# A change to a kernel

A Trainium2 kernel in raw Bass. Each change is traced through the code before it is run; then its result is given, and at the end why.

## The inputs

From the reference program:

~~~python
kernel_name = 'mk_conv_preact_d1_conv_nchw512_015b0d'
_drawn_inputs = setup_inputs
def setup_inputs(seed: int = 0):
    np.random.seed(seed)
    _w = jnp.asarray
    def _rec_inputs():
        import jax
        import jax.numpy as jnp
        _gk = jax.random.key(seed)
        x = -0.0001732 + 1 * jax.random.normal(jax.random.fold_in(_gk, 1), (4, 512, 48, 48), jnp.float32)
        return x
    x = _rec_inputs()
    def _L0_conv_setup():
        import jax, jax.numpy as jnp
        import numpy as np
        HEADS = 8
        key = jax.random.key(seed)
        ks = jax.random.split(key, 6)
        b, c, w, h = (4, 512, 48, 48)
        qc, vc = (512, 512)
        s = 1.0 / np.sqrt(c)
        return {'x': jax.random.normal(ks[0], (b, c, w, h), dtype=jnp.float32), 'Wq': jax.random.normal(ks[1], (qc, c), dtype=jnp.float32) * s, 'Wk': jax.random.normal(ks[2], (qc, c), dtype=jnp.float32) * s, 'Wv': jax.random.normal(ks[3], (vc, c), dtype=jnp.float32) * s, 'Wsc': jax.random.normal(ks[4], (vc, c), dtype=jnp.float32) * s, 'gamma': jax.random.normal(ks[5], (1, vc, 1, 1), dtype=jnp.float32)}
    _L0_conv_all = _L0_conv_setup()
    _L0_conv_in = {k: v for k, v in _L0_conv_all.items() if k in ('Wq', 'Wk', 'Wv', 'Wsc', 'gamma', )}
    del _L0_conv_all
    return {
        "x": x,
        "L0_conv_Wq": _L0_conv_in["Wq"],
        "L0_conv_Wk": _L0_conv_in["Wk"],
        "L0_conv_Wv": _L0_conv_in["Wv"],
        "L0_conv_Wsc": _L0_conv_in["Wsc"],
        "L0_conv_gamma": _L0_conv_in["gamma"],
    }
def setup_inputs(seed=0):
    import zlib
    import numpy as np
    out = dict(_drawn_inputs(seed))
    spreads = {}
    factors = {}
    for name, (base, spread) in spreads.items():
        noise = np.random.default_rng([zlib.crc32(name.encode()), seed]).standard_normal(out[name].shape)
        drawn = base * np.exp(spread * noise) if base else spread * noise
        out[name] = jnp.asarray(drawn.astype(out[name].dtype))
    for name, factor in factors.items():
        out[name] = (out[name] * factor).astype(out[name].dtype)
    return out
~~~

## The kernel

This version passes the check below. Parts that the changes do not touch are left out, as marked.

~~~python
from contextlib import ExitStack
import concourse.bass as bass
from concourse import mybir
F32 = mybir.dt.float32
F16 = mybir.dt.float16
BF16 = mybir.dt.bfloat16
ALU = mybir.AluOpType
ACT = mybir.ActivationFunctionType
AX = mybir.AxisListType
P = 128
BATCH, C, N = 4, 512, 48 * 48
HEADS = 8
D = C // HEADS
CT = C // P
BLOCKS = HEADS // 2
CH = 384
NCH = N // CH
QT = CH // P
MT = N // P
V1 = 2 * D + 1
# ... lines 21 to 27 stand in the diff
QS = 8.0
# ... lines 29 to 38 stand in the diff
        def sb(name, shape, dt):
            return ctx.enter_context(nc.sbuf_tensor(name, shape, dt))
        def sem(name):
            return ctx.enter_context(nc.semaphore(name))
        QK = sb("QK", [P, 2, 2, 4, N], F16)
        QH, KH, QB, KB = (QK[:, :, :, i, :] for i in range(4))
        V = sb("V", [P, MT, HEADS * V1], F16)
        xh = sb("xh", [P, CT, N], F16)
        xl = sb("xl", [P, CT, N], F16)
        WT = sb("WT", [P, 4, 2, CT, C], F16)
        PE32 = sb("PE32", [P, PB, PAIR], F32)
        PLO = sb("PLO", [P, PB, PAIR], F16)
        xr = sb("xr", [P, N], F32)
        gx = sb("gx", [P, CT, CH], F32)
        attn = sb("attn", [P, N], F32)
        Oe = sb("Oe", [P, 2, QT, V1], F32)
        gam = sb("gam", [P, C], F32)
        identf = sb("identf", [P, P], F32)
        identh = sb("identh", [P, P], F16)
# ... lines 58 to 61 left out
        c16 = sb("c16", [P, 4 * MT], F16)
        cT = sb("cT", [4 * MT, P], F16)
        rc = sb("rc", [P, 2, QT, 1], F32)
        stat = sb("stat", [P, CT, NCH * 6], F32)
        mv = sb("mv", [P, CT, 2], F32)
        gn = sb("gn", [P, 11, CT], F32)
        gn_mean, gn_dev, gn_sq, gn_var, gn_ve, gn_root, gn_r, gn_a, gn_b, gn_rstd, gn_bias = (
            gn[:, i, :] for i in range(11))
# ... lines 70 to 77 stand in the diff
        s_wld = sem("s_wld")
        s_gam = sem("s_gam")
        s_d = sem("s_d")
        s_hi = sem("s_hi")
        s_dfree = sem("s_dfree")
        s_score = sem("s_score")
# ... lines 84 to 87 left out
        s_mx = sem("s_mx")
        s_mxf = sem("s_mxf")
        s_oe = sem("s_oe")
        s_rc = sem("s_rc")
        s_pool = sem("s_pool")
        s_post = sem("s_post")
        s_cc = sem("s_cc")
        s_ct = sem("s_ct")
# ... lines 96 to 101 stand in the diff
        s_gh = sem("s_gh")
        s_gno = sem("s_gno")
        s_rstd = sem("s_rstd")
        s_gv = sem("s_gv")
        s_mark = sem("s_mark")
        s_phase = sem("s_phase")
        s_gn0 = sem("s_gn0")
        s_gn = sem("s_gn")
        s_gs = sem("s_gs")
        s_ld = [sem(f"s_ld{i}") for i in range(3)]
        s_add = sem("s_add")
        s_st = [sem(f"s_st{i}") for i in range(3)]
        block = ctx.enter_context(nc.Block())
        class At:
# ... lines 116 to 122 stand in the diff
                self.gn = self.gn + b
                self.ring = self.ring + b * (BLOCKS + 4)
                self.qk = self.qk + b * BLOCKS
                self.mxblk = self.mxblk + b * BLOCKS
# ... lines 127 to 143 stand in the diff
                    inside = "" if last else ("", "stats", "norm", "")[j]
                    do.attend(at, b, j, following, inside)
# ... lines 146 to 150 left out
                    if inside == "stats":
                        do.root(at)
# ... lines 153 to 161 stand in the diff
                a = At()
                a.d, a.hi, a.blk, a.gs, a.gn = at.d, at.hi, at.blk, at.gs, at.gn
                a.ring, a.qk, a.mxblk = at.ring, at.qk, at.mxblk
                return a.goto_body(b)
# ... lines 166 to 171 stand in the diff
                chunk(c, False)
# ... lines 173 to 178 stand in the diff
                if inside == "norm":
                    at.gn += 1
        @block.sync
        def _(sp):
            class Do(Phases):
                def weights(self, at):
                    for i, w in enumerate((wq, wk, wv, wsc)):
                        dst = wnat[i // 2][:, (i % 2) * CT * C:(i % 2 + 1) * CT * C]
# ... lines 187 to 235 stand in the diff
                            for h in range(2):
                                hp = slice(h * D, (h + 1) * D)
                                for lane, to, parts in ((0, 0, slice(1, 3)),
                                                        (0, 2, slice(1, 4, 2)),
# ... lines 240 to 250 stand in the diff
                    sp.wait_ge(s_ct, at.mxblk)
                    for h in range(2):
                        for r in range(2):
# ... lines 254 to 263 stand in the diff
                        self.stats(at, b + 1)
# ... lines 265 to 279 left out
        def _(pe):
            def claim(at, exps=True):
                if exps and not (isinstance(at.blk, int) and at.blk == 0):
                    pe.wait_ge(s_exp, exps_before(at))
                pe.wait_ge(s_dfree, at.d)
                pe.sem_inc(s_phase, 1)
            def three(dst, terms):
                n = 0
                for lhs, rhs in terms:
                    last = pe.matmul(dst, lhs, rhs, start=n == 0, stop=n == len(terms) - 1)
                    n += 1
                return last
            PARTS3 = [(0, 0), (0, 1), (1, 0)]
            xp = (xh, xl)
            class Do(Phases):
                def weights(self, at):
                    pe.wait_ge(s_const, 5)
                    pe.wait_ge(s_wld, 64)
                    for w in range(4):
                        wn = wnat[w // 2][:, (w % 2) * CT * C:(w % 2 + 1) * CT * C].rearrange(
                            "p (t c) -> p t c", t=CT)
                        for t in range(CT):
                            n = w * CT + t
                            if n >= 2:
                                pe.wait_ge(s_dfree, n - 1)
                            for o in range(CT):
                                last = pe.transpose(SL[n % 2][:, 0, o * P:(o + 1) * P],
                                                    wn[:, o, t * P:(t + 1) * P], identf[:, :])
# ... lines 308 to 314 stand in the diff
                    pe.wait_ge(s_gv, 3 * at.gs - 2)
                    pe.matmul(SL[0][:, 0, 0:CT], gmat[:, :], mv[:, :, 0], start=True, stop=True).then_inc(s_d, 1)
# ... lines 317 to 389 stand in the diff
                        pe.wait_ge(s_pack[u], PACK * (NCH // 2) * at.qk)
                    pe.wait_ge(s_crow, 64 * at.mxblk)
                    claim(at, exps=False)
                    def weigh(q, kk, first=False):
# ... lines 394 to 408 left out
                        last.then_inc(s_pfree, 1)
                    def chunk(c, first):
# ... lines 411 to 421 stand in the diff
                                                 QB[0:D + 2, par, h, bass.ds(c * CH, CH)],
                                                 start=False, stop=True)
                            last.then_inc(s_score, 1)
                            if k >= 2:
                                weigh(q, k - 2, first)
                            elif not first:
                                weigh(q - 1, MT + k - 2)
# ... lines 429 to 450 left out
        def _(act):
            class Do(Phases):
                def weights(self, at):
                    for n in range(U_W):
                        act.wait_ge(s_d, n + 1)
                        act.activation(WT[:, n // CT, 0, n % CT, :], SL[n % 2][:, 0, :], ACT.Copy,
# ... lines 457 to 463 stand in the diff
                    act.activation(gn_root, gn_ve, ACT.Sqrt).then_inc(s_gs, 1)
# ... lines 465 to 517 stand in the diff
                        act.activation(Oe[:, :, :, :],
                                       OB[:, :, 0:QT * OW].rearrange("p h (i x) -> p h i x", x=OW)[:, :, :, 0:V1],
                                       ACT.Copy).then_inc(s_oe, 1)
                    def chunk(c, first):
                        q = at.blk * NCH + c
                        for k in range(MT):
                            if k == 2 and not first:
                                evacuate(q - 1)
                            act.wait_ge(s_score, q * MT + k + 1)
                            if not (first and k < PB):
                                act.wait_ge(s_pfree, q * MT + k - PB + 1)
                            act.activation(PE32[:, k % PB, :].rearrange("p (h n) -> p h n", h=2),
                                           SL[k % 2][:, :, 0:CH], ACT.Exp, scale=1.0 / SS).then_inc(s_exp, 1)
                            if k == 6 and inside == "norm":
                                self.norm_piece(at.gn, c)
# ... lines 533 to 541 left out
        @block.vector
# ... lines 543 to 549 stand in the diff
                    for n in range(U_W):
                        dve.wait_ge(s_hi, n + 1)
                        nc.vector.scalar_tensor_tensor(
                            out=WT[:, n // CT, 1, n % CT, :], in0=SL[n % 2][:, 0, :], scalar=WS,
# ... lines 554 to 571 stand in the diff
                    def link(ins):
# ... lines 573 to 575 left out
                    dve.wait_ge(s_gst, NCH * at.gs)
# ... lines 577 to 594 left out
                    nc.vector.tensor_scalar(gn_bias, gn_b, -1.0, None, ALU.mult).then_inc(s_rstd, 1)
# ... lines 596 to 652 stand in the diff
                    nc.vector.tensor_scalar(c16[:, 0:2 * MT], cmx[:, :], -1.0 / ONE, None, ALU.mult).then_inc(s_cc, 1)
                    dve.wait_ge(s_cc, n + 2)
                    nc.vector.scalar_tensor_tensor(out=c16[:, 2 * MT:], in0=cmx[:, :], scalar=-1.0 / ONE,
# ... lines 656 to 668 stand in the diff
                        nc.vector.tensor_tensor(
                            PLO[:, k % PB, 0:SHARE], PE32[:, k % PB, 0:SHARE],
                            PE32[:, k % PB, 0:SHARE].bitcast(BF16)[:, 1:2 * SHARE:2],
                            ALU.subtract).then_inc(s_rest, 1)
                    def chunk(c, first):
# ... lines 674 to 680 stand in the diff
                                split(q - 1, MT - 1)
                            if k == 4 and not first:
                                invert(q - 1)
                            if k == 9 and inside == "stats":
                                self.stats_piece(at.gs, c)
# ... lines 686 to 706 left out
        def _(pool):
            class Do(Phases):
                def weights(self, at):
# ... lines 710 to 715 stand in the diff
                        nc.gpsimd.affine_select(out=m[:, :], in_=m[:, :], compare_op=ALU.not_equal, fill=1.0,
# ... lines 717 to 723 left out
                    nc.gpsimd.affine_select(out=g, in_=g, compare_op=ALU.is_ge, fill=0.0, base=GROUP - 1,
                                            pattern=[[GROUP, P // GROUP], [0, GROUP]], channel_multiplier=-1
# ... lines 726 to 732 stand in the diff
                def norm_piece(self, g, c):
                    pool.wait_ge(s_gh, NCH * g + c + 1)
# ... lines 735 to 760 stand in the diff
                        step = 4 + 2 * q
                        sums = Oe[:, :, :, 0:D]
                        pool.wait_ge(s_oe, q + 1)
                        nc.gpsimd.tensor_tensor(sums, sums, Oe[:, :, :, D:2 * D], ALU.add).then_inc(s_pool, 1)
# ... lines 765 to 774 left out
                    def chunk(c, first):
                        q = at.blk * NCH + c
                        for k in range(MT):
                            pool.wait_ge(s_exp, q * MT + k + 1)
                            nc.gpsimd.tensor_tensor(
                                PLO[:, k % PB, SHARE:], PE32[:, k % PB, SHARE:],
                                PE32[:, k % PB, SHARE:].bitcast(BF16)[:, 1:2 * (PAIR - SHARE):2],
                                ALU.subtract).then_inc(s_restp, 1)
                            if k == 8 and not first:
                                weigh_by(q - 1, c - 1)
                            if k == 14 and inside == "norm":
                                self.norm_piece(at.gn, c)
# ... lines 787 to 814 left out
~~~

## The check

Each version is built for the chip and then run in the instruction-level simulator with its race detector on. The run must end, and the outputs must be finite and agree with the reference within bounds. A version can fail by a data race, a semaphore race, a deadlock, NaN or inf, wrong values, a read of memory that it has not written, or a refusal by the build. The simulator fills memory that was never written with NaN and refuses most reads of bytes that still belong to an earlier tile. The race detector takes semaphore waits and drains, with what follows from them, as order. Queue order serves between TensorE's matmuls and transposes, except in the row-tile case below; on another engine it does not order a compute instruction's write after an earlier compute instruction's read, whatever the distance. It also counts as data races, when nothing orders them, two engines on one PSUM bank and 32-partition quadrant, reads included; two matmuls from different row tiles of one tiling mode into one bank and quadrant; and two Pool instructions in which different Q7 cores both read or both write the same 16 partitions, the cores being counted from each operand's start partition. A wait on an engine's compute instruction covers its earlier compute instructions. Most reads of SBUF or PSUM bytes last written under another tensor's name are refused, padding included.

## Change 1, to the kernel above

~~~diff
--- before.py
+++ after.py
@@ -21,7 +21,7 @@
 OW = V1 + 1
 PB = 3
 PAIR = 2 * CH
-PARTS = N // PAIR
+PARTS = N // CH
 GROUP = C // 32
 EPS = 1e-5
 WS = 64.0
@@ -29,10 +29,13 @@
 ONE = 256.0
 SS = QS * QS
 UNITS = NCH * MT
+TOPS = 2 * UNITS
 PACK = 6 * 16
-SHARE = 512
+SHARE = 384
 G4 = CT * CH
-U_W, U_GN, U_SC, U_V, U_QK, U_SHIFT, U_FIN = 4 * CT, 2, CT * 3, MT, NCH, 1, 3
+U_W, U_GN, U_SC, U_V, U_QK, U_FIN = 4 * CT, 2, CT * 3, MT, NCH, 3
+OPEN_TOPS = (range(0, 7), range(7, 14), range(14, 21), range(21, 29), range(29, 36))
+Q_PARTS = ((0, 1), (1, NCH // 2))
 def build(nc, x, wq, wk, wv, wsc, gamma, out):
     ctx = ExitStack()
     with ctx:
@@ -70,8 +73,9 @@
         SL = [ctx.enter_context(nc.psum_tensor(f"SL{i}", [P, 2, 512], F32)) for i in range(2)]
         MX = ctx.enter_context(nc.psum_tensor("MX", [P, 2, 512], F32))
         OB = ctx.enter_context(nc.psum_tensor("OB", [P, 2, 512], F32))
-        stage = PE32[:, :, :].rearrange("p a n -> p (a n)")[:, 0:2 * PAIR].bitcast(F16).rearrange(
+        stage = gx[:, :, :].rearrange("p t n -> p (t n)").bitcast(F16).rearrange(
             "p (s a n) -> p s a n", s=2, a=4)
+        gx3 = (gx[:, :, :], *(t[:, 0:G4].rearrange("p (t n) -> p t n", t=CT) for t in (xr, attn)))
         wnat = [t[:, :, :].rearrange("p t n -> p (t n)").bitcast(F32) for t in (xh, xl)]
         xrc = xr[:, :].rearrange("p (s n) -> p s n", s=3)
         s_const = sem("s_const")
@@ -96,6 +100,9 @@
         s_crow = sem("s_crow")
         s_pack = [sem(f"s_pack{i}") for i in range(2)]
         s_qk = sem("s_qk")
+        s_sh = sem("s_sh")
+        s_g0 = [sem(f"s_g0{i}") for i in range(3)]
+        s_gl = sem("s_gl")
         s_gx = sem("s_gx")
         s_gst = sem("s_gst")
         s_gt = sem("s_gt")
@@ -116,7 +123,7 @@
             def __init__(self):
                 self.d = self.hi = self.blk = self.gs = self.gn = self.ring = self.qk = self.mxblk = 0
             def goto_body(self, b):
-                self.d = self.d + b * (U_GN + U_SC + U_V + BLOCKS * (U_QK + U_SHIFT + U_FIN))
+                self.d = self.d + b * (U_GN + U_SC + U_V + BLOCKS * (U_QK + U_FIN))
                 self.hi = self.hi + b * (U_V + BLOCKS * U_QK)
                 self.blk = self.blk + b * BLOCKS
                 self.gs = self.gs + b
@@ -127,17 +134,17 @@
                 return self
         def program(eng, do):
             at = At()
-            do.stats(at)
+            do.open_stats(at)
             do.weights(at)
             do.root(at)
-            do.norm(at)
-            do.shortcut(at, 0)
-            do.values(at)
-            do.qk(at, 0)
-            do.maxima(at)
+            do.open_norm(at)
+            do.qk(at, 0, 0)
+            do.qk(at, 0, 1)
+            do.opening(at)
             do.shift_parts(at)
-            do.qk(at, 1)
+            do.qk(at, 1, 0)
             do.shift(at, 0)
+            do.qk(at, 1, 1)
             def body(b, at, last):
                 for j in range(BLOCKS):
                     following = not last or j + 1 < BLOCKS
@@ -153,9 +160,11 @@
                     if j == BLOCKS - 1 and not last:
                         do.values(at)
                     if not last or j + 2 < BLOCKS:
-                        do.qk(at, (j + 2) % BLOCKS)
+                        do.qk(at, (j + 2) % BLOCKS, 0)
                     if following:
                         do.shift(at, (j + 1) % 2)
+                    if not last or j + 2 < BLOCKS:
+                        do.qk(at, (j + 2) % BLOCKS, 1)
                     if inside != "norm":
                         do.finish(at, b, j)
             def placed(b):
@@ -166,6 +175,13 @@
             with eng.Fori(0, BATCH - 1) as b:
                 body(b, placed(b), False)
             body(BATCH - 1, placed(BATCH - 1), True)
+        def pairs(eng, part, chunks):
+            lo, hi = Q_PARTS[part]
+            if hi - lo == 1:
+                chunks(lo, 0)
+            else:
+                with eng.Fori(lo, hi) as a:
+                    chunks(a, lo)
         def attend_chunks(eng, chunk):
             chunk(0, True)
             with eng.Fori(1, NCH) as c:
@@ -173,6 +189,16 @@
         def exps_before(at):
             return at.blk * UNITS
         class Phases:
+            def qk_done(self, at, part):
+                lo, hi = Q_PARTS[part]
+                at.d += 2 * (hi - lo)
+                at.hi += 2 * (hi - lo)
+                at.qk += part
+            def opened(self, at):
+                at.d += U_SC + U_V
+                at.hi += U_V
+                at.ring += CT
+                at.mxblk += 1
             def inside(self, at, inside):
                 if inside == "stats":
                     at.gs += 1
@@ -187,49 +213,73 @@
                         sp.dma_start(dst.rearrange("p (t c) -> p t c", t=CT),
                                      w.rearrange("(t p) c -> p t c", p=P)).then_inc(s_wld, 16)
                     sp.dma_start(gam[:, :], gamma.partition_broadcast(P)).then_inc(s_gam, 16)
-                def pieces(self, b, g, done, before):
-                    if not (isinstance(before[1], int) and before[1] == 0):
-                        sp.wait_ge(*before)
+                def pieces(self, b, done, before):
                     rows = x[bass.ds(b * C, C), :].rearrange("(t p) n -> p t n", p=P)
-                    def chunk(c, first):
-                        if not first:
-                            sp.wait_ge(done, NCH * g + c)
+                    with sp.Fori(0, NCH) as c:
+                        sp.wait_ge(done, before + c)
                         sp.dma_start(gx[:, :, :], rows[:, :, bass.ds(c * CH, CH)]).then_inc(s_gx, 16)
-                    attend_chunks(sp, chunk)
-                def stats(self, at, b=0):
-                    self.pieces(b, at.gs, s_gst, (s_gno, NCH * at.gs))
+                def open_stats(self, at):
+                    rows = x[0:C, :].rearrange("(t p) n -> p t n", p=P)
+                    for c in range(NCH):
+                        if c >= 3:
+                            sp.wait_ge(s_gst, c - 2)
+                        sp.dma_start(gx3[c % 3], rows[:, :, c * CH:(c + 1) * CH]).then_inc(s_g0[c % 3], 16)
                     at.gs += 1
+                def open_norm(self, at):
+                    rows = x[0:C, :].rearrange("(t p) n -> p t n", p=P)
+                    for c in range(NCH):
+                        if c < 3:
+                            sp.wait_ge(s_gst, NCH - 2 + c)
+                        else:
+                            sp.wait_ge(s_gl, c - 2)
+                        sp.dma_start(gx3[c % 3], rows[:, :, c * CH:(c + 1) * CH]).then_inc(s_g0[c % 3], 16)
+                    at.gn += 1
+                def stage_packed(self, at):
+                    for u in range(2):
+                        sp.wait_ge(s_pack[u], PACK * (NCH // 2) * at.qk)
+                def stats(self, at, b):
+                    self.stage_packed(at)
+                    self.pieces(b, s_gst, NCH * at.gs)
+                    at.gs += 1
+                def norm(self, at, b):
+                    self.stage_packed(at)
+                    self.pieces(b, s_gno, NCH * (at.gn - 1) + 1)
+                    at.gn += 1
                 def root(self, at):
                     at.d += U_GN
-                def norm(self, at, b=0):
-                    self.pieces(b, at.gn, s_gno, (s_gst, NCH * (at.gn + 1)))
-                    at.gn += 1
                 def piece(self, at, n):
                     if isinstance(at.ring, int) and at.ring + n // 3 == 0:
                         return
                     sp.wait_ge(s_st[n % 3], 16 * (at.ring + n // 3))
                 def shortcut(self, at, b):
+                    xv, ov = (t[bass.ds(b * C, C), :].rearrange("(a r p) n -> p a r n", p=P, r=2)
+                              for t in (x, out))
                     def load(n):
                         self.piece(at, n)
-                        sp.dma_start(xrc[:, n % 3, :], x[bass.ds(b * C + (n // 3) * P, P),
-                                     (n % 3) * PAIR:(n % 3 + 1) * PAIR]).then_inc(s_ld[n % 3], 16)
+                        sp.dma_start(xrc[:, n % 3, :].rearrange("p (r n) -> p r n", r=2),
+                                     xv[:, n % 2, :, n // 2 * CH:(n // 2 + 1) * CH]).then_inc(s_ld[n % 3], 16)
                     for n in range(3):
                         load(n)
                     for n in range(U_SC):
                         sp.wait_ge(s_add, 3 * at.ring + n + 1)
-                        sp.dma_start(out[bass.ds(b * C + (n // 3) * P, P),
-                                     (n % 3) * PAIR:(n % 3 + 1) * PAIR], xrc[:, n % 3, :]
+                        sp.dma_start(ov[:, n % 2, :, n // 2 * CH:(n // 2 + 1) * CH],
+                                     xrc[:, n % 3, :].rearrange("p (r n) -> p r n", r=2)
                                      ).then_inc(s_st[n % 3], 16)
                         if n + 3 < U_SC:
                             load(n + 3)
                     at.ring += CT
                     at.d += U_SC
+                def opening(self, at):
+                    ring = at.ring
+                    self.shortcut(at, 0)
+                    at.ring, at.d = ring, at.d - U_SC
+                    self.opened(at)
                 def values(self, at):
                     at.d += U_V
                     at.hi += U_V
-                def qk(self, at, j):
+                def qk(self, at, j, part):
                     par = j % 2
-                    with sp.Fori(0, NCH // 2) as a:
+                    def chunks(a, lo):
                         for u in range(2):
                             q0 = a * PAIR + u * CH
                             sp.wait_ge(s_qk, at.qk * NCH + a * 2 + u + 1)
@@ -240,11 +290,8 @@
                                                         (D, 0, slice(0, 3, 2))):
                                     sp.dma_start(QK[lane:lane + D, par, h, to:to + 2, bass.ds(q0, CH)],
                                                  stage[hp, u, parts, :]).then_inc(s_pack[u], 16)
-                    at.qk += 1
-                    at.d += U_QK
-                    at.hi += U_QK
-                def maxima(self, at):
-                    at.mxblk += 1
+                    pairs(sp, part, chunks)
+                    self.qk_done(at, part)
                 def shift_parts(self, at):
                     pass
                 def shift(self, at, par):
@@ -254,10 +301,10 @@
                             row = (2 * r + h) * MT
                             sp.dma_start(QB[D + r:D + r + 1, par, h, :].rearrange("o (a n) -> o a n", n=P),
                                          cT[row:row + MT, :]).then_inc(s_crow, 16)
-                    at.d += U_SHIFT
                 def attend(self, at, b, j, following, inside):
+                    for s in range(3):
+                        sp.wait_ge(s_st[s], 16 * at.ring)
                     for n in range(3):
-                        self.piece(at, n)
                         sp.dma_start(xrc[:, n, :], out[bass.ds(b * C + j * P, P), n * PAIR:(n + 1) * PAIR]
                                      ).then_inc(s_ld[n], 16)
                     if inside == "stats":
@@ -308,7 +355,7 @@
                             last.then_inc(s_d, 1)
                     at.d += U_W
                     at.hi += U_W
-                def stats(self, at):
+                def open_stats(self, at):
                     at.gs += 1
                 def root(self, at):
                     claim(at)
@@ -317,73 +364,78 @@
                     pe.wait_ge(s_gv, 3 * at.gs - 1)
                     pe.matmul(SL[1][:, 0, 0:CT], gmat[:, :], gn_var, start=True, stop=True).then_inc(s_d, 1)
                     at.d += U_GN
-                def norm(self, at):
+                def open_norm(self, at):
                     at.gn += 1
+                def sum_shortcut(self, at, d, c, n):
+                    pe.wait_ge(s_dfree, d - 1)
+                    for u in range(2):
+                        o0 = (2 * n + u) * P
+                        last = three(SL[n][:, u, 0:CH], [
+                            (WT[:, 3, wp, t, o0:o0 + P], xp[p][:, t, bass.ds(c * CH, CH)])
+                            for t in range(CT) for wp, p in PARTS3])
+                    last.then_inc(s_d, 1)
+                def sum_values(self, at, d, m, u):
+                    pe.wait_ge(s_dfree, d - 1)
+                    three(OB[:, u, :], [
+                        (xp[p][:, t, bass.ds(m * P, P)], WT[:, 2, wp, t, :])
+                        for t in range(CT) for wp, p in PARTS3]).then_inc(s_d, 1)
                 def shortcut(self, at, b):
-                    pe.wait_ge(s_gno, NCH * at.gn)
+                    pe.wait_ge(s_gno, NCH * (at.gn - 1) + 1)
                     claim(at)
-                    with pe.Fori(0, CT // 2) as a:
-                        for n in range(6):
-                            pe.wait_ge(s_dfree, at.d + a * 6 + n - 1)
-                            for u in range(2):
-                                q0 = (n % 3) * PAIR + u * CH
-                                last = three(SL[n % 2][:, u, 0:CH], [
-                                    (WT[:, 3, wp, t, bass.ds(a * 2 * P + (n // 3) * P, P)],
-                                     xp[p][:, t, q0:q0 + CH]) for t in range(CT) for wp, p in PARTS3])
-                            last.then_inc(s_d, 1)
+                    with pe.Fori(0, NCH) as c:
+                        for n in range(2):
+                            self.sum_shortcut(at, at.d + 2 * c + n, c, n)
                     at.ring += CT
                     at.d += U_SC
                 def values(self, at):
                     claim(at)
                     with pe.Fori(0, MT // 2) as a:
                         for u in range(2):
-                            pe.wait_ge(s_dfree, at.d + a * 2 + u - 1)
-                            three(SL[u][:, 0, :], [
-                                (xp[p][:, t, bass.ds(a * 2 * P + u * P, P)], WT[:, 2, wp, t, :])
-                                for t in range(CT) for wp, p in PARTS3]).then_inc(s_d, 1)
+                            self.sum_values(at, at.d + a * 2 + u, a * 2 + u, u)
                     at.d += U_V
                     at.hi += U_V
-                def qk(self, at, j):
+                def opening(self, at):
+                    for u in range(2):
+                        pe.wait_ge(s_pack[u], PACK * (NCH // 2) * at.qk)
                     claim(at)
-                    with pe.Fori(0, NCH // 2) as a:
+                    def chunk(c, first):
+                        for n in range(5):
+                            for k in OPEN_TOPS[n]:
+                                self.top(0, c * 2 * MT, c, k, not (first and k < 2))
+                            if n < 3:
+                                self.sum_values(at, at.d + c * 5 + n, c * 3 + n, n % 2)
+                            else:
+                                self.sum_shortcut(at, at.d + c * 5 + n, c, n - 3)
+                    attend_chunks(pe, chunk)
+                    self.opened(at)
+                def qk(self, at, j, part):
+                    def chunks(a, lo):
                         for u in range(2):
-                            pe.wait_ge(s_dfree, at.d + a * 2 + u - 1)
+                            pe.wait_ge(s_dfree, at.d + (a - lo) * 2 + u - 1)
                             for w in range(2):
                                 last = three(SL[u][:, w, 0:CH], [
                                     (WT[:, w, wp, t, j * P:(j + 1) * P],
                                      xp[p][:, t, bass.ds(a * PAIR + u * CH, CH)])
                                     for t in range(CT) for wp, p in PARTS3])
                             last.then_inc(s_d, 1)
-                    at.qk += 1
-                    at.d += U_QK
-                    at.hi += U_QK
-                def top(self, dst, par, c, k):
+                    if part == 0:
+                        if isinstance(at.qk, int) and at.qk == 0:
+                            pe.wait_ge(s_gl, NCH)
+                        claim(at)
+                    pairs(pe, part, chunks)
+                    self.qk_done(at, part)
+                def top(self, par, n, c, k, wait=True):
                     i, h, t = k // (2 * PARTS), k // PARTS % 2, k % PARTS
-                    for u in range(2):
-                        k0 = t * PAIR + u * CH
-                        last = pe.matmul(dst[:, u, 0:CH], QH[:, par, h, bass.ds(c * CH + i * P, P)],
-                                         KH[:, par, h, k0:k0 + CH], start=True, stop=True)
-                    last.then_inc(s_mx, 1)
-                def maxima(self, at):
-                    for u in range(2):
-                        pe.wait_ge(s_pack[u], PACK * (NCH // 2) * at.qk)
-                    claim(at)
-                    def chunk(c, first):
-                        for k in range(MT):
-                            if not (first and k < 3):
-                                pe.wait_ge(s_mxf, c * MT + k - 2)
-                            self.top((MX, SL[0], SL[1])[k % 3], 0, c, k)
-                    attend_chunks(pe, chunk)
-                    pe.wait_ge(s_mxf, UNITS)
-                    at.mxblk += 1
+                    if wait:
+                        pe.wait_ge(s_mxf, n + k - 1)
+                    pe.matmul(MX[:, k % 2, 0:CH], QH[:, par, h, bass.ds(c * CH + i * P, P)],
+                              KH[:, par, h, t * CH:(t + 1) * CH], start=True, stop=True).then_inc(s_mx, 1)
                 def shift_parts(self, at):
                     pass
                 def shift(self, at, par):
-                    claim(at)
                     pe.wait_ge(s_cc, 3 * at.mxblk)
-                    pe.transpose(SL[0][0:4 * MT, 0, :].bitcast(F16)[:, 0:P], c16[:, :], identh[:, :]
-                                 ).then_inc(s_d, 1)
-                    at.d += U_SHIFT
+                    pe.transpose(MX[0:4 * MT, 0, :].bitcast(F16)[:, 0:P], c16[:, :], identh[:, :]
+                                 ).then_inc(s_sh, 1)
                 def attend(self, at, b, j, following, inside):
                     par = j % 2
                     for u in range(2):
@@ -411,11 +463,12 @@
                         q = at.blk * NCH + c
                         for k in range(MT):
                             if following:
-                                pe.wait_ge(s_mxf, (at.mxblk * NCH + c) * MT + k)
-                                self.top(MX, 1 - par, c, k)
+                                self.top(1 - par, (at.mxblk * NCH + c) * 2 * MT, c, 2 * k)
                             if not (first and k < 2):
                                 pe.wait_ge(s_exp, q * MT + k - 1)
                             for h in range(2):
+                                if following and h:
+                                    self.top(1 - par, (at.mxblk * NCH + c) * 2 * MT, c, 2 * k + 1)
                                 pe.matmul(SL[k % 2][:, h, 0:CH], KH[:, par, h, k * P:(k + 1) * P],
                                           QH[:, par, h, bass.ds(c * CH, CH)], start=True, stop=False)
                                 last = pe.matmul(SL[k % 2][:, h, 0:CH], KB[0:D + 2, par, h, k * P:(k + 1) * P],
@@ -457,7 +510,7 @@
                                        scale=WS).then_inc(s_hi, 1)
                     at.d += U_W
                     at.hi += U_W
-                def stats(self, at):
+                def open_stats(self, at):
                     at.gs += 1
                 def root(self, at):
                     act.wait_ge(s_gv, 3 * at.gs)
@@ -465,53 +518,57 @@
                     at.d += U_GN
                 def norm_piece(self, g, c):
                     act.wait_ge(s_rstd, g + 1)
-                    act.wait_ge(s_gx, 16 * (NCH * (2 * g + 1) + c + 1))
+                    act.wait_ge(s_gx, 16 * (NCH * (2 * g - 1) + c + 1))
                     for t in range(CT):
                         last = act.activation(gx[:, t, :], gx[:, t, :], ACT.Identity,
                                               bias=gn_bias[:, t:t + 1], scale=gn_rstd[:, t:t + 1])
                     last.then_inc(s_gt, 1)
                     act.wait_ge(s_gt, NCH * g + c + 1)
                     act.activation(xh[:, :, bass.ds(c * CH, CH)], gx[:, :, :], ACT.Copy).then_inc(s_gh, 1)
-                def norm(self, at):
-                    with act.Fori(0, NCH) as c:
-                        self.norm_piece(at.gn, c)
+                def open_norm(self, at):
+                    for c in range(NCH):
+                        act.wait_ge(s_gt, c + 1)
+                        act.activation(xh[:, :, c * CH:(c + 1) * CH], gx3[c % 3], ACT.Copy).then_inc(s_gh, 1)
                     at.gn += 1
                 def shortcut(self, at, b):
                     at.ring += CT
                     at.d += U_SC
+                def take_values(self, d, m, u):
+                    act.wait_ge(s_d, d + 1)
+                    vv = V[:, bass.ds(m, 1), :].rearrange("p a (h x) -> p (a h) x", x=V1)
+                    act.activation(vv[:, :, D:2 * D], OB[:, u, :].rearrange("p (h d) -> p h d", d=D),
+                                   ACT.Copy, scale=QS / WS).then_inc(s_hi, 1)
                 def values(self, at):
                     with act.Fori(0, MT // 2) as a:
                         for u in range(2):
-                            act.wait_ge(s_d, at.d + a * 2 + u + 1)
-                            vv = V[:, bass.ds(a * 2 + u, 1), :].rearrange("p a (h x) -> p (a h) x", x=V1)
-                            act.activation(vv[:, :, D:2 * D],
-                                           SL[u][:, 0, :].rearrange("p (h d) -> p h d", d=D),
-                                           ACT.Copy, scale=QS / WS).then_inc(s_hi, 1)
+                            self.take_values(at.d + a * 2 + u, a * 2 + u, u)
                     at.d += U_V
                     at.hi += U_V
-                def qk(self, at, j):
-                    def chunks(a):
+                def opening(self, at):
+                    with act.Fori(0, NCH) as c:
+                        for n in range(3):
+                            self.take_values(at.d + c * 5 + n, c * 3 + n, n % 2)
+                    self.opened(at)
+                def qk(self, at, j, part):
+                    def chunks(a, lo):
                         for u in range(2):
-                            act.wait_ge(s_d, at.d + a * 2 + u + 1)
+                            act.wait_ge(s_d, at.d + (a - lo) * 2 + u + 1)
                             if not (isinstance(a, int) and isinstance(at.qk, int) and a + at.qk == 0):
                                 act.wait_ge(s_pack[u], PACK * (NCH // 2 * at.qk + a))
                             act.activation(stage[:, u, 1:3, :], SL[u][:, :, 0:CH],
                                            ACT.Copy, scale=QS / WS).then_inc(s_hi, 1)
-                    chunks(0)
-                    with act.Fori(1, NCH // 2) as a:
-                        chunks(a)
-                    at.qk += 1
-                    at.d += U_QK
-                    at.hi += U_QK
-                def maxima(self, at):
-                    at.mxblk += 1
+                    if part == 0 and isinstance(at.qk, int) and at.qk == 0:
+                        act.wait_ge(s_gl, NCH)
+                    if part == 0 and not isinstance(at.qk, int):
+                        act.wait_ge(s_gno, NCH * (at.gn - 1) + 1)
+                        act.wait_ge(s_gst, NCH * at.gs)
+                    pairs(act, part, chunks)
+                    self.qk_done(at, part)
                 def shift_parts(self, at):
                     pass
                 def shift(self, at, par):
-                    at.d += U_SHIFT
+                    pass
                 def attend(self, at, b, j, following, inside):
-                    for u in range(2):
-                        act.wait_ge(s_pack[u], PACK * (NCH // 2) * at.qk)
                     def evacuate(q):
                         act.wait_ge(s_pfree, (q + 1) * MT)
                         act.wait_ge(s_post, q + 1)
@@ -543,7 +600,6 @@
         def _(dve):
             class Do(Phases):
                 def weights(self, at):
-                    nc.vector.memset(gn[:, :, :], 0.0).then_inc(s_gn0, 1)
                     nc.vector.memset(QK[D:D + 2, :, :, 3, :], ONE).then_inc(s_const, 1)
                     nc.vector.memset(V[:, :, :].rearrange("p a (h x) -> p (a h) x", x=V1)[:, :, 2 * D:V1],
                                      1.0).then_inc(s_const, 1)
@@ -554,18 +610,22 @@
                             in1=WT[:, n // CT, 0, n % CT, :], op0=ALU.mult, op1=ALU.subtract
                             ).then_inc(s_dfree, 1)
                     dve.wait_ge(s_gam, 16)
-                    dve.wait_ge(s_gn0, 1)
                     nc.vector.tensor_scalar(gam[:, :], gam[:, :], 1.0 / QS, None, ALU.mult).then_inc(s_const, 1)
                     at.d += U_W
                     at.hi += U_W
                 def stats_piece(self, g, c):
-                    dve.wait_ge(s_gx, 16 * (2 * NCH * g + c + 1))
+                    dve.wait_ge(s_gx, 16 * (2 * NCH * (g - 1) + c + 1))
                     for t in range(CT):
                         last = nc.vector.bn_stats(stat[:, t, bass.ds(c * 6, 6)], gx[:, t, :])
                     last.then_inc(s_gst, 1)
-                def stats(self, at):
-                    with dve.Fori(0, NCH) as c:
-                        self.stats_piece(at.gs, c)
+                def open_stats(self, at):
+                    nc.vector.memset(gn[:, :, :], 0.0).then_inc(s_gn0, 1)
+                    for c in range(NCH):
+                        dve.wait_ge(s_g0[c % 3], 16 * (c // 3 + 1))
+                        for t in range(CT):
+                            last = nc.vector.bn_stats(stat[:, t, c * 6:c * 6 + 6], gx3[c % 3][:, t, :])
+                        last.then_inc(s_gst, 1)
+                    dve.wait_ge(s_gn0, 1)
                     at.gs += 1
                 def root(self, at):
                     steps = [(at.gs - 1) * 9]
@@ -596,57 +656,81 @@
                     dve.wait_ge(s_rstd, at.gs)
                     dve.sem_inc(s_dfree, 2)
                     at.d += U_GN
-                def norm(self, at):
+                def open_norm(self, at):
+                    def scale(c):
+                        dve.wait_ge(s_g0[c % 3], 16 * (2 + c // 3 + 1))
+                        for t in range(CT):
+                            last = nc.vector.tensor_scalar(
+                                gx3[c % 3][:, t, :], gx3[c % 3][:, t, :], gn_mean[:, t:t + 1],
+                                gn_rstd[:, t:t + 1], ALU.subtract, ALU.mult)
+                        last.then_inc(s_gt, 1)
+                    scale(0)
+                    for c in range(NCH):
+                        if c + 1 < NCH:
+                            scale(c + 1)
+                        dve.wait_ge(s_gh, c + 1)
+                        nc.vector.tensor_tensor(xl[:, :, c * CH:(c + 1) * CH], gx3[c % 3],
+                                                xh[:, :, c * CH:(c + 1) * CH], ALU.subtract).then_inc(s_gl, 1)
                     at.gn += 1
+                def add_shortcut(self, d, ring, a, n):
+                    dve.wait_ge(s_ld[n % 3], 16 * (ring + a * 2 + n // 3 + 1))
+                    dve.wait_ge(s_d, d + 1)
+                    piece = xrc[:, n % 3, :].rearrange("p (u n) -> p u n", u=2)
+                    nc.vector.scalar_tensor_tensor(
+                        out=piece, in0=SL[n % 2][:, :, 0:CH], scalar=1.0 / WS, in1=piece,
+                        op0=ALU.mult, op1=ALU.add).then_inc(s_add, 1)
+                    dve.wait_ge(s_add, 3 * ring + a * 6 + n + 1)
+                    dve.sem_inc(s_dfree, 1)
+                def rest_values(self, hi, m, u):
+                    dve.wait_ge(s_hi, hi + 1)
+                    vv = V[:, bass.ds(m, 1), :].rearrange("p a (h x) -> p (a h) x", x=V1)
+                    nc.vector.scalar_tensor_tensor(
+                        out=vv[:, :, 0:D], in0=OB[:, u, :].rearrange("p (h d) -> p h d", d=D),
+                        scalar=QS / WS, in1=vv[:, :, D:2 * D], op0=ALU.mult, op1=ALU.subtract
+                        ).then_inc(s_dfree, 1)
                 def shortcut(self, at, b):
-                    with dve.Fori(0, CT // 2) as a:
+                    with dve.Fori(0, 2) as a:
                         for n in range(6):
-                            dve.wait_ge(s_ld[n % 3], 16 * (at.ring + a * 2 + n // 3 + 1))
-                            dve.wait_ge(s_d, at.d + a * 6 + n + 1)
-                            piece = xrc[:, n % 3, :].rearrange("p (u n) -> p u n", u=2)
-                            nc.vector.scalar_tensor_tensor(
-                                out=piece, in0=SL[n % 2][:, :, 0:CH], scalar=1.0 / WS, in1=piece,
-                                op0=ALU.mult, op1=ALU.add).then_inc(s_add, 1)
-                            dve.wait_ge(s_add, 3 * at.ring + a * 6 + n + 1)
-                            dve.sem_inc(s_dfree, 1)
+                            self.add_shortcut(at.d + a * 6 + n, at.ring, a, n)
                     at.ring += CT
                     at.d += U_SC
                 def values(self, at):
                     with dve.Fori(0, MT // 2) as a:
                         for u in range(2):
-                            dve.wait_ge(s_hi, at.hi + a * 2 + u + 1)
-                            vv = V[:, bass.ds(a * 2 + u, 1), :].rearrange("p a (h x) -> p (a h) x", x=V1)
-                            nc.vector.scalar_tensor_tensor(
-                                out=vv[:, :, 0:D], in0=SL[u][:, 0, :].rearrange("p (h d) -> p h d", d=D),
-                                scalar=QS / WS, in1=vv[:, :, D:2 * D], op0=ALU.mult, op1=ALU.subtract
-                                ).then_inc(s_dfree, 1)
+                            self.rest_values(at.hi + a * 2 + u, a * 2 + u, u)
                     at.d += U_V
                     at.hi += U_V
-                def qk(self, at, j):
-                    with dve.Fori(0, NCH // 2) as a:
+                def opening(self, at):
+                    with dve.Fori(0, 2) as a:
+                        for e in range(3):
+                            c = a * 3 + e
+                            for n in range(5):
+                                for k in OPEN_TOPS[n]:
+                                    self.top(c * 2 * MT, c, k)
+                                if n < 3:
+                                    self.rest_values(at.hi + c * 3 + n, c * 3 + n, n % 2)
+                                else:
+                                    self.add_shortcut(at.d + c * 5 + n, at.ring, a, 2 * e + n - 3)
+                    self.opened(at)
+                def qk(self, at, j, part):
+                    def chunks(a, lo):
                         for u in range(2):
-                            dve.wait_ge(s_hi, at.hi + a * 2 + u + 1)
+                            dve.wait_ge(s_hi, at.hi + (a - lo) * 2 + u + 1)
                             nc.vector.scalar_tensor_tensor(
                                 out=stage[:, u, 0:4:3, :], in0=SL[u][:, :, 0:CH], scalar=QS / WS,
                                 in1=stage[:, u, 1:3, :], op0=ALU.mult, op1=ALU.subtract).then_inc(s_qk, 1)
                             dve.wait_ge(s_qk, at.qk * NCH + a * 2 + u + 1)
                             dve.sem_inc(s_dfree, 1)
-                    at.qk += 1
-                    at.d += U_QK
-                    at.hi += U_QK
-                def top(self, src, n, c, k):
+                    pairs(dve, part, chunks)
+                    self.qk_done(at, part)
+                def top(self, n, c, k):
                     i, h, t = k // (2 * PARTS), k // PARTS % 2, k % PARTS
                     dve.wait_ge(s_mx, n + k + 1)
                     nc.vector.tensor_reduce(mx3[:, h, bass.ds(c * QT * PARTS + i * PARTS + t, 1)],
-                                            src[:, :, 0:CH], AX.XY, ALU.max).then_inc(s_mxf, 1)
-                def maxima(self, at):
-                    with dve.Fori(0, NCH) as c:
-                        for k in range(MT):
-                            self.top((MX, SL[0], SL[1])[k % 3], c * MT, c, k)
-                    at.mxblk += 1
+                                            MX[:, k % 2, 0:CH], AX.X, ALU.max).then_inc(s_mxf, 1)
                 def shift_parts(self, at):
                     n = 3 * (at.mxblk - 1)
-                    dve.wait_ge(s_mxf, at.mxblk * UNITS)
+                    dve.wait_ge(s_mxf, at.mxblk * TOPS)
                     nc.vector.tensor_reduce(cmx[:, :], mx3[:, :, :].rearrange("p h (m t) -> p (h m) t", t=PARTS),
                                             AX.X, ALU.max).then_inc(s_cc, 1)
                     dve.wait_ge(s_cc, n + 1)
@@ -656,13 +740,10 @@
                                                    in1=c16[:, 0:2 * MT], op0=ALU.mult, op1=ALU.subtract
                                                    ).then_inc(s_cc, 1)
                 def shift(self, at, par):
-                    dve.wait_ge(s_d, at.d + 1)
+                    dve.wait_ge(s_sh, at.mxblk)
                     if not (isinstance(at.mxblk, int) and at.mxblk == 1):
                         dve.wait_ge(s_crow, 64 * (at.mxblk - 1))
-                    nc.vector.tensor_copy(cT[:, :], SL[0][0:4 * MT, 0, :].bitcast(F16)[:, 0:P]).then_inc(s_ct, 1)
-                    dve.wait_ge(s_ct, at.mxblk)
-                    dve.sem_inc(s_dfree, 1)
-                    at.d += U_SHIFT
+                    nc.vector.tensor_copy(cT[:, :], MX[0:4 * MT, 0, :].bitcast(F16)[:, 0:P]).then_inc(s_ct, 1)
                 def attend(self, at, b, j, following, inside):
                     def split(q, k):
                         dve.wait_ge(s_exp, q * MT + k + 1)
@@ -674,7 +755,8 @@
                         q = at.blk * NCH + c
                         for k in range(MT):
                             if following:
-                                self.top(MX, (at.mxblk * NCH + c) * MT, c, k)
+                                self.top((at.mxblk * NCH + c) * 2 * MT, c, 2 * k)
+                                self.top((at.mxblk * NCH + c) * 2 * MT, c, 2 * k + 1)
                             if k:
                                 split(q, k - 1)
                             elif not first:
@@ -710,6 +792,7 @@
                     nc.gpsimd.memset(identf[:, :], 0.0).then_inc(s_pool, 1)
                     nc.gpsimd.memset(identh[:, :], 0.0).then_inc(s_pool, 1)
                     nc.gpsimd.memset(rc[:, :, :, :], 0.0).then_inc(s_post, 1)
+                    nc.gpsimd.memset(Oe[:, :, :, :], 0.0).then_inc(s_gno, 1)
                     nc.gpsimd.memset(gmat[:, :], 1.0 / GROUP).then_inc(s_pool, 1)
                     pool.wait_ge(s_pool, 3)
                     for m in (identf, identh):
@@ -726,7 +809,7 @@
                                             ).then_inc(s_const, 1)
                     at.d += U_W
                     at.hi += U_W
-                def stats(self, at):
+                def open_stats(self, at):
                     at.gs += 1
                 def root(self, at):
                     at.d += U_GN
@@ -735,26 +818,22 @@
                     pool.sem_inc(s_mark, 1)
                     nc.gpsimd.tensor_tensor(xl[:, :, bass.ds(c * CH, CH)], gx[:, :, :],
                                             xh[:, :, bass.ds(c * CH, CH)], ALU.subtract).then_inc(s_gno, 1)
-                def norm(self, at):
-                    with pool.Fori(0, NCH) as c:
-                        self.norm_piece(at.gn, c)
+                def open_norm(self, at):
                     at.gn += 1
+                def opening(self, at):
+                    self.opened(at)
                 def shortcut(self, at, b):
                     at.ring += CT
                     at.d += U_SC
                 def values(self, at):
                     at.d += U_V
                     at.hi += U_V
-                def qk(self, at, j):
-                    at.qk += 1
-                    at.d += U_QK
-                    at.hi += U_QK
-                def maxima(self, at):
-                    at.mxblk += 1
+                def qk(self, at, j, part):
+                    self.qk_done(at, part)
                 def shift_parts(self, at):
                     pass
                 def shift(self, at, par):
-                    at.d += U_SHIFT
+                    pass
                 def attend(self, at, b, j, following, inside):
                     pool.wait_ge(s_d, at.d)
                     def weigh_by(q, c):
~~~

### Trace

1. Hunks in order.
- Constants: `PARTS` 3 to 6, `TOPS` = 216, `SHARE` 384, `U_SHIFT` gone, `OPEN_TOPS` and `Q_PARTS` new.
- `stage` moves from `PE32` to `gx`; `gx3` views `gx`, `xr`, `attn`.
- Semaphores `s_sh`, `s_g0[3]`, `s_gl` are added.
- Program order: `open_stats`, `open_norm`, split `qk`, merged `opening`.
- SP: new loads, `stage_packed`, shortcut pieces reordered.
- PE: shortcut by column chunk; values go to `OB[:, u, :]`; tops use one `MX` bank each; the shift transpose goes to `MX`.
- ACT, DVE and Pool follow. Pool adds a memset of `Oe` that increments `s_gno`.

2. Views. `gx` is 4*384*4 = 6144 bytes per partition, which is 3072 fp16 = 2*4*384, so `stage` fits exactly. `G4` = 1536 fits in 2304-wide `xr` and `attn`. Each view keeps its tensor's name.

3. Opening stats and norm. Slot c%3 gets two loads in stats and two in norm. SP's norm load 0 waits `s_gst` >= 4, and chunk 3 was the last stats user of slot 0. Load 3 waits `s_gl` >= 1. DVE waits `16 * (2 + c // 3 + 1)`: 48 at c=0, 64 at c=5. Can DVE stall in `scale(3)`? It runs at c=2, after the `s_gl` increment of c=0, so load 3 can go. DVE's read of its own scaled chunk waits `s_gh`, which ACT raises after `s_gt`; that orders the read after the write.

4. `gx` as stage. ACT waits `s_gl` >= 6 before its first stage write. In the loop it waits `s_gno` and `s_gst`. In the last body `at.qk` is an int, so those waits vanish; but no stats or norm run there, and the preceding `qk(0, 0)` in the loop had the waits. SP waits `PACK * 3 * at.qk` before it refills `gx`. Six DMAs of 16 per u and trip give 96. Closed by `stage_packed`.

5. Piece counters. With gs = gn = 1 entering the loop, DVE waits `s_gx` 16(c+1) and ACT 16(6+c+1). `s_gno` starts at 1 from the memset, so SP's norm chunk c waits 1+c, and the shortcut at gn=2 waits 7. These counts agree.

6. Is the Pool memset of `Oe` ordered before ACT's first write? `s_post` alone comes from the earlier `rc` memset. The later `affine_select(...).then_inc(s_const, 1)` follows the `Oe` memset on Pool, and PE waits `s_const` 5; ACT then follows PE's `s_d`. Ordered.

7. Tops. i = k//12, h = k//6%2, t = k%6 over 36 values covers 3*2*6. Top k waits `n + k - 1`, so top k-2 has been reduced: chunk 1, k=0 waits 35. Bank k%2 is consistent because 36 is even. In attend, tops 2k and 2k+1 continue the count at `mxblk*216`.

8. Shift in `MX` bank 0. The transpose waits `s_cc` 3*mxblk, which follows `s_mxf` = mxblk*216. DVE waits `s_sh`. Could the next attend's top 0 overwrite bank 0 before the copy is finished? PE waits `s_crow` 64*mxblk first; those DMAs follow `s_ct`. That line closes it.

9. Opening units run V0(OB0), V1(OB1), V2(OB0), S0(SL0), S1(SL1), each waiting `s_dfree` >= unit-1, so the unit two earlier is free. V2 needs V0 free, exactly two back; the next chunk's V0 needs V2, three back. Shortcut piece 2c+n matches SP's `n % 2`, `n // 2` and DVE's `2 * e + n - 3`. PE, DVE and SP use one order, and top 9 waits for top 7, which DVE reaches after value 0; PE has already issued value 0. No cycle.

10. Split qk. Part 0 covers a=0, part 1 a=1,2; `(a - lo)` keeps d and hi right. Shift no longer uses `SL`, so part 1 starting with `s_dfree` >= d-1 is enough. SP waits all of `s_st` at 16*ring before it reads `out`.

11. Values inside the loop. Formerly they wrote `SL[u][:, 0, :]`, and `claim` waits `s_exp`, the reader of `SL`. Now `sum_values` writes `OB[:, u, :]`, and ACT's `evacuate` reads `OB[:, :, 0:QT * OW]` into `Oe`. What orders PE's write after the last evacuation of attend j=3? `evacuate(q)` waits `s_pfree` (q+1)*18, PE's last weigh, and `s_post`, then increments `s_oe`. The `values` call waits `s_exp` >= blk*108, `s_dfree` >= at.d, then `s_dfree` >= d-1. Neither names `s_oe`.

12. Does `s_dfree` imply it indirectly? That would need a unit freed after the evacuation but before values. Attend adds no d units. The batch total is `U_GN + U_SC + U_V + BLOCKS * (U_QK + U_FIN)`. `root` runs at j=1. The j=3 `finish` comes after values and qk. The shortcut cannot sit between attend 3 and values, since its loads would overwrite `xrc`, which attend 3 fills for that later `finish`. So at.d was freed before or during attend 3, and does not cover the evacuation of chunk 5.

13. Does `s_exp` help? ACT's last exp precedes the last evacuation on its queue, because the evacuation needs the final weigh, which needs that exp. So `s_exp` is met early. PE may begin value 0 with `start` in OB bank 0 right after its last weigh, while ACT is waiting for or doing its read of the same banks. The Trainium skill's PSUM page says two engines on one bank and quadrant at once raise a collision, with no arbitration. Queue order on PE says nothing about ACT.

14. The tail of PE's attend and the body of `weigh` are left out; an `s_oe` wait after the last weigh there would close step 13. A wait at the first weigh of a chunk would not. No printed line supplies it.

15. `SHARE` 384 splits DVE and Pool at 0:384 and 384:768 without overlap. `shortcut` in the loop keeps `SL` and `claim`. The removed ACT `s_pack` wait in attend guarded `PE32`, which no longer holds the stage.

16. Weighing. Counters, views and the opening hold. The one access without a printed order is PE's values write into `OB` after attend j=3 against ACT's last evacuation, first met in loop trip b=0. The forecast is a data race on those PSUM banks; the doubt is the hidden attend tail.

Verdict before the run: it fails with a data race (chance of passing: 40 in 100).

### Result

The version failed with a data race.

~~~text
PsumBankConflict: PSUM bank conflict (core 0): Activation READ(OB) and the earlier PE WRITE(OB) both use PSUM bank 6, partitions 0-31, and nothing orders them: the earlier instruction is PE instruction #9634 and engine Activation is only synchronized with PE instructions through #9630.
Prior Instruction I-7989 :  PE Matmult out=[dt.float32@OB_set:[[1024, 128], [1, 512]]] in=[dt.float16@WT_set+8704:[[16384, 128], [1, 512]], dt.float16@xh_set:R[PE_tmp_7987][[9216, 128], [1, 128]]] start_tensor_calc=False stop_tensor_calc=False tile_size=(128, 128) tile_position=(0, 0) 
Current Instruction I-13767 : ACT Activation wait:S[s_post]>=R[Activation_tmp_13761] out=[dt.float32@Oe_set:[[774, 128], [1, 774]]] in=[dt.float32@OB_set:[[1024, 128], [512, 2], [130, 3], [1, 129]], 0, 1, 0] func=ActivationFunctionType.Copy  update:S[s_oe]++1
~~~

## Trying a fix

Steps 11 to 13 found it. Activation READ(OB) in bank 6 is `evacuate`; PE #9634, reading `WT_set+8704` (w=2, t=1), belongs to `values`. Activation follows PE only through #9630. PE `values` has to wait for the evacuation count on `s_oe`.

~~~diff
--- before.py
+++ after.py
@@ -390,4 +390,5 @@
                 def values(self, at):
                     claim(at)
+                    pe.wait_ge(s_oe, at.blk * NCH)
                     with pe.Fori(0, MT // 2) as a:
                         for u in range(2):
~~~

Evacuation q raises `s_oe` to q+1, so `at.blk * NCH` covers chunk 5 of the finished block before value 0 writes `OB`. That evacuation needs earlier PE weighs and Pool's previous post, not values, so no cycle is visible. The opening calls `sum_values` before any evacuation and needs no wait. The count relies on `at.blk` having advanced in the left-out attend tail, as `claim` likely does. A second fault hidden behind this one remains the main risk. Chance of passing: 85 in 100.

The patched version passed the check.

The run confirms that the `s_oe` wait removes the reported conflict and that no other fault shows under this check; the patched version was not run on a chip. The patch cures the fault. The overlap that it removes, of the first value sums with a block's last evacuation, was the fault itself. The wait could also stand before `claim(at)`. The count rests on where the left-out lines advance `at.blk`, which the forecast marked as likely.

## Why change 1 failed

The deciding rule, from the skill's PSUM page, is that two engines may not touch one PSUM bank and quadrant unordered. Before the change `values` wrote `SL[u][:, 0, :]`, whose ACT reader, the exp, is covered by the `s_exp` wait in `claim`.

A chip could be harmed: where the two overlap in time, the skill gives a collision error and wrong reads, and the new sums could replace outputs not yet evacuated.

The trace in hindsight. Steps 11 to 13 decided it and hold. Step 14's doubt about the left-out tail of PE's attend is settled for this pair: the message shows nothing ordering the write against the read. Step 12 rested partly on the left-out order of `shortcut` and `finish`; its inference that `s_dfree` gives no cover agrees with the message. The trace named no second fault, and the patched version showed none.

To carry over. When a change moves a PSUM accumulation to a bank with another reader, check that the writer's waits cover that reader's completion, directly or through what they follow from; here `s_exp` covered the exp's reads of `SL` but not ACT's evacuation of `OB`, which signals `s_oe`.
